# A change to a kernel

A Trainium2 kernel in raw Bass. Each change is traced through the code before it is run; then its result is given, and at the end why.

## The inputs

The reference program's inputs, by name, type and shape:

~~~text
x: float32 [8, 100, 512]
ctx_1024: float32 [8, 722, 512]
mask_Bx1x1xS2_ik0: int32 [8, 1, 1, 722]
g_xattn: float32 [2]
g_ffn: float32 [2]
L0_xattn_Wq: float32 [512, 512]
L0_xattn_Wk: float32 [512, 512]
L0_xattn_Wv: float32 [512, 512]
L0_xattn_Wp: float32 [512, 512]
L0_xattn_bp: float32 [512]
L0_xattn_ln_g: float32 [32]
L0_xattn_ln_b: float32 [32]
L0_ffn_gate_weight: float32 [32, 512]
L0_ffn_e_score_correction_bias: float32 [32]
L0_ffn_experts_gate_up: float32 [32, 512, 512]
L0_ffn_experts_down: float32 [32, 512, 256]
L0_ffn_shared_gate_w: float32 [512, 512]
L0_ffn_shared_up_w: float32 [512, 512]
L0_ffn_shared_down_w: float32 [512, 512]
L1_xattn_Wq: float32 [512, 512]
L1_xattn_bq: float32 [512]
L1_xattn_Wk: float32 [512, 512]
L1_xattn_bk: float32 [512]
L1_xattn_Wv: float32 [512, 512]
L1_xattn_bv: float32 [512]
L1_xattn_Wo: float32 [512, 512]
L1_xattn_bo: float32 [512]
L1_ffn_w_router: float32 [8, 512]
L1_ffn_w_gate: float32 [1024, 512]
L1_ffn_w_down: float32 [8, 512, 1024]
~~~

## The kernel

This version passes the check below. Parts that the changes do not touch are left out, as marked.

~~~python
from contextlib import ExitStack
import concourse.bass as bass
from concourse import mybir
F32 = mybir.dt.float32
F32R = mybir.dt.float32r
I32 = mybir.dt.int32
ALU = mybir.AluOpType
ACT = mybir.ActivationFunctionType
AX = mybir.AxisListType.X
P = 128
B, SQ, SK, D = 8, 100, 722, 512
NT = B * SQ
NK = D // P
H = 16
HD = D // H
GH = P // HD
NG = H // GH
# ... lines 18 to 20 left out
KOFF = 512 - KHALF[0]
LN_EPS = 1e-5
L0_SCALE = 8.0 / HD
L1_SCALE = float(1.0 / (HD ** 0.5))
NEG = 1e9
E0, I0, TOP0, GRP0, TOPG0 = 32, 256, 6, 8, 4
MB0 = (NT * TOP0 + E0 * (P - 1)) // P
W0_SCALE = 2.5
E1, HID1, TOP1 = 8, 1024, 2
NI1 = HID1 // P
CAP1 = -(-NT * 5 // (E1 * 4))
C_LNG, C_LNB, C_BK, C_BQ, C_BV, C_GX, C_GF = 0, 1, 2, 6, 10, 14, 16
NCOLS = 18
PRIMED = 1
def prime(eng, *sems):
    for s in sems:
        eng.sem_inc(s, PRIMED)
class Chain:
    def __init__(self, eng, sem):
        self.eng, self.sem, self.n = eng, sem, 0
    def step(self, ins):
        self.n += 1
        ins.then_inc(self.sem, 1)
        self.eng.wait_ge(self.sem, self.n)
# ... lines 45 to 48 left out
def project_context(nc, sem, A, S):
    with ExitStack() as ctx:
        sb = lambda name, shape, dt=F32: ctx.enter_context(nc.sbuf_tensor(name, shape, dt))
# ... lines 52 to 60 left out
        mask_raw = sb("mask_raw", [P, SK], I32)
# ... lines 62 to 67 left out
        kst = [[sb(f"kst{L}_{part}", [P, SK], F32R) for part in "hl"] for L in range(2)]
# ... lines 69 to 73 left out
        row = slice(KOFF, KOFF + SK)
# ... lines 75 to 95 left out
        def _(sp):
            prime(sp, *k_stored, *v_stored)
            for i, n in enumerate(w_names):
# ... lines 99 to 103 left out
            with sp.Fori(0, B // 2) as it:
                for par in range(2):
                    n = it * 2 + par
                    sp.wait_ge(k1f_done, n * NK + PRIMED)
                    sp.dma_start(mask_raw[:], A["mask"][bass.ds(n, 1), :].broadcast_to([P, SK])).then_inc(mask_in, 16)
# ... lines 109 to 126 left out
        def _(pe):
            prime(pe, v_done)
            def product(out, wt, k, cols, first, last):
                wh, wl, xh, xl = wt
                nc.tensor.matmul(out, wh, xh, start=first, stop=False)
# ... lines 132 to 174 left out
        def _(act):
            prime(act, ln_done, *hi_done)
            for i, n in enumerate(w_names):
# ... lines 178 to 185 left out
            with act.Fori(0, B // 2) as it:
                for par in range(2):
# ... lines 188 to 190 left out
                    for m in range(NK):
                        r = n * NK + m
                        act.wait_ge(k0_done, r + 1)
                        nc.scalar.activation(sq[:], psK[0][:, row], ACT.Square).then_inc(sq_done, 1)
# ... lines 195 to 197 left out
                        nc.scalar.activation(lnv[:], psR[:, row], ACT.Ln, bias=S["eps"][:, 0:1]).then_inc(ln_done, 1)
# ... lines 199 to 205 left out
        def _(pool):
            prime(pool, *lo_done)
# ... lines 208 to 223 left out
        def _(dve):
            prime(dve, k0n_done, k1f_done, *v_copied)
            link = Chain(dve, dch).step
            dve.wait_ge(w_in[0], 16)
            heads = w_raw[:, 0].rearrange("p c (h d) -> p (c h) d", d=HD)
            link(nc.vector.tensor_reduce(w_mean[:], heads, axis=AX, op=ALU.add))
            link(nc.vector.tensor_scalar(w_mean[:], w_mean[:], 1.0 / HD, None, ALU.mult))
            nc.vector.tensor_tensor(heads, heads, w_mean[:].unsqueeze(2).broadcast_to([P, NK * H, HD]), ALU.subtract).then_inc(w_hid, 1)
            for i, n in enumerate(w_names):
                dve.wait_ge(w_hid, i + 2)
                nc.vector.tensor_tensor(w_lo[n][:], w_raw[:, i % 2], w_hi[n][:], ALU.subtract).then_inc(w_ready, 1)
            with dve.Fori(0, B // 2) as it:
                for par in range(2):
# ... lines 237 to 240 left out
                    for m in range(NK):
# ... lines 242 to 251 left out
                        nc.vector.tensor_tensor(k0n[:], psK[0][:, row], lnv[:], ALU.mult).then_inc(k0n_done, 1)
# ... lines 253 to 255 left out
                        nc.vector.tensor_scalar(k0f[:], k0n[:], S["cols"][:, C_LNG:C_LNG + 1], S["cols"][:, C_LNB:C_LNB + 1],
                                                ALU.mult, ALU.add).then_inc(k0f_done, 1)
                        dve.wait_ge(k1_done, r + 1)
                        dve.wait_ge(lo_done[1], r + PRIMED)
                        nc.vector.scalar_tensor_tensor(k1f[:], psK[1][:, row], S["cols"][:, C_BK + m:C_BK + m + 1], keep[:],
                                                       ALU.add, ALU.mult).then_inc(k1f_done, 1)
                        v_out(3 * m + 2)
def norm_and_transpose(nc, sem, tag, S, T, ps_t):
# ... lines 264 to 268 left out
    def vector(dve, link):
# ... lines 270 to 276 left out
        nc.vector.tensor_scalar(var, mv[:, :, 1], LN_EPS, None, ALU.add).then_inc(mv_done, 1)
# ... lines 278 to 280 left out
        link(nc.vector.tensor_tensor(t, y, y, ALU.mult))
        link(nc.vector.tensor_tensor(t, t, var, ALU.mult))
        link(nc.vector.tensor_scalar(t, t, -0.5, 1.5, ALU.mult, ALU.add))
        link(nc.vector.tensor_tensor(t, t, y, ALU.mult))
        for b in range(B):
            nc.vector.tensor_scalar(xn[:, b, :], x[:, b, :], mv[:, b, 0:1], t[:, b:b + 1], ALU.subtract, ALU.mult).then_inc(xn_done, 1)
# ... lines 287 to 306 left out
def norm_tiles(sb):
    return {"xn": sb("xn", [SQ, B, D]), "xT": sb("xT", [P, NK, NT]), "st": sb("bn_st", [SQ, B, 6]),
            "mv": sb("bn_mv", [SQ, B, 2]), "rs": sb("bn_rs", [SQ, 4 * B])}
def queries(nc, sem, L, A, S):
    HALF = NT // 2
    tag = f"q{L}"
    with ExitStack() as ctx:
        sb = lambda name, shape, dt=F32: ctx.enter_context(nc.sbuf_tensor(f"{tag}_{name}", shape, dt))
        ps = lambda name, shape: ctx.enter_context(nc.psum_tensor(f"{tag}_{name}", shape, F32))
# ... lines 316 to 335 left out
        def _(sp):
            sp.dma_start(wq[:], A[f"wT_q{L}"].rearrange("(c p) n -> p c n", p=P)).then_inc(w_in, 16)
            for i, (m, h) in enumerate(steps):
                sp.wait_ge(lo_done, i + 1)
                sp.wait_ge(hi_done, i + 1)
                for part, t in enumerate((q_hi, q_lo)):
# ... lines 342 to 345 left out
        def _(pe):
# ... lines 347 to 354 left out
            for i, (m, h) in enumerate(steps):
# ... lines 356 to 364 left out
        def _(act):
# ... lines 366 to 383 left out
        def _(dve):
            link = Chain(dve, dch).step
            dve.wait_ge(w_in, 16)
            if L == 0:
                heads = wq[:].rearrange("p c (h d) -> p (c h) d", d=HD)
                link(nc.vector.tensor_reduce(w_mean[:], heads, axis=AX, op=ALU.add))
                link(nc.vector.tensor_scalar(w_mean[:], w_mean[:], 1.0 / HD, None, ALU.mult))
                link(nc.vector.tensor_scalar(gb[:], S["cols"][:, C_LNG:C_LNB + 1], L0_SCALE, None, ALU.mult))
                nc.vector.tensor_tensor(heads, heads, w_mean[:].unsqueeze(2).broadcast_to([P, NK * H, HD]), ALU.subtract).then_inc(w_done, 1)
# ... lines 393 to 395 left out
            for i, (m, h) in enumerate(steps):
# ... lines 397 to 399 left out
                if L == 0:
                    dve.wait_ge(rstd_done, i + 1)
                    link(nc.vector.tensor_tensor(qn[:, i % 2], ps_q[i % 2][:, 0:HALF], lnv[:, i % 2], ALU.mult))
                    nc.vector.tensor_scalar(qf[:, i % 2], qn[:, i % 2], gb[:, 0:1], gb[:, 1:2], ALU.mult, ALU.add).then_inc(qf_done, 1)
                else:
                    dve.wait_ge(q_done, i + 1)
                    nc.vector.tensor_scalar(qf[:, i % 2], ps_q[i % 2][:, 0:HALF], S["cols"][:, C_BQ + m:C_BQ + m + 1], -L1_SCALE,
                                            ALU.add, ALU.mult).then_inc(qf_done, 1)
# ... lines 408 to 411 left out
def attention(nc, sem, L, A, S):
    tag = f"a{L}"
    with ExitStack() as ctx:
        sb = lambda name, shape, dt=F32: ctx.enter_context(nc.sbuf_tensor(f"{tag}_{name}", shape, dt))
        ps = lambda name, shape: ctx.enter_context(nc.psum_tensor(f"{tag}_{name}", shape, F32))
        k_st = [sb(f"k_st{i}", [3 * HD, GH, SK], F32R) for i in range(NG)]
        q_st = [sb(f"q_st{i}", [3 * HD, GH, SQ], F32R) for i in range(NG)]
# ... lines 419 to 422 left out
        mask_raw = sb("mask_raw", [SQ, SK], I32) if L else None
# ... lines 424 to 426 left out
        rsum = sb("rsum", [SQ, 2, GH])
        rinv = sb("rinv", [SQ, GH])
# ... lines 429 to 433 left out
        row = slice(KOFF, KOFF + SK)
# ... lines 435 to 447 left out
        def bodies(eng, body):
            body(0, first=True)
# ... lines 450 to 453 left out
        def _(sp):
            with sp.Fori(0, B) as b:
                if L:
                    sp.wait_ge(mask_done, b + PRIMED)
                    sp.dma_start(mask_raw[:], A["mask"][bass.ds(b, 1), :].broadcast_to([SQ, SK])).then_inc(mask_in, 16)
                for g in range(NG):
                    sp.wait_ge(rt_done[g], b + PRIMED)
                    for quad, (qp, kp) in enumerate(((0, 0), (0, 1), (1, 0))):
                        rows = slice(quad * HD, (quad + 1) * HD)
                        sp.dma_start(q_st[g][rows].bitcast(F32), S["Q"][qp, g * P:(g + 1) * P, bass.ds(b * SQ, SQ)]
# ... lines 464 to 470 left out
        def _(pe):
            prime(pe, *rt_done)
            def body(b, first=False, last=False):
                def scores(i):
                    n, g = b * H + i, i % H // GH
                    if i % GH == 0:
                        pe.wait_ge(loaded[g], (b + i // H + 1) * 16 * LOADS)
                    if not (first and i < 2):
                        pe.wait_ge(max_done if L else exp_done, n - 1)
                    for col, w, at in key_halves():
                        ins = nc.tensor.matmul(psS[i % 2][0:SQ, at:at + w], q_st[g][:, i % GH, :],
                                               k_st[g][:, i % GH, col:col + w], start=True, stop=True)
# ... lines 483 to 492 left out
                def values(i):
                    n, g, j = b * H + i, i % H // GH, i % GH
                    pe.wait_ge(tv_out, n + 1 + PRIMED)
                    pe.wait_ge(ts_out, n + 1 + PRIMED)
                    if j == 0 and not (first and g < 2):
                        pe.wait_ge(normed, b * NG + (i // GH - 1))
# ... lines 499 to 506 left out
                if first:
                    scores(0)
                    scores(1)
                for i in range(H):
# ... lines 511 to 513 left out
                    if not (first and i == 0):
                        values(i - 1)
                    if i % GH == 1 and not (first and i == 1):
                        sums_transpose(i // GH - 1)
# ... lines 518 to 523 left out
        def _(act):
            prime(act, ts_out)
            def body(b, first=False, last=False):
                def second_part(i):
                    n = b * H + i
                    act.wait_ge(t_done, n + 1)
                    if not (first and i < 2):
                        act.wait_ge(pv_done, n - 1)
                    nc.scalar.copy(probT[i % 2][:, CV * SQ:], psT[1][:, 0:(KC - CV) * SQ]).then_inc(ts_out, 1)
                for i in range(H):
                    n, g = b * H + i, i // GH
                    act.wait_ge(max_done, n + 1)
                    if not (first and i < 2):
                        act.wait_ge(t_done, n - 1)
                    if i % GH == 0 and not (first and g < 2):
                        act.wait_ge(rinv_done, b * NG + (g - 1))
                    src = scored[i % 4][:] if L else psS[i % 2][0:SQ, row]
                    nc.scalar.activation(prob[i % 2][:, 0:SK], src, ACT.Exp, bias=nmax[:, i % 4:i % 4 + 1], scale=-1.0 if L else 1.0,
                                         accum_out=rsum[:, g % 2, i % GH:i % GH + 1]).then_inc(exp_done, 1)
                    if not (first and i == 0):
# ... lines 544 to 548 left out
        def _(dve):
            prime(dve, mask_done, tv_out)
            for t in prob:
                nc.vector.memset(t[:, SK:], 0.0).then_inc(zeroed, 1)
            def body(b, first=False, last=False):
                def mask(after):
# ... lines 555 to 557 left out
                    nc.vector.tensor_scalar(masked[:], mask_raw[:], 0.0, NEG, ALU.is_equal, ALU.mult).then_inc(mask_done, 1)
                    dve.wait_ge(mask_done, b + (after + 1 + PRIMED))
                def row_max(i):
                    n = b * H + i
                    dve.wait_ge(s_done, n + 1)
                    if not (first and i < 4):
                        dve.wait_ge(exp_done, n - 3)
                    out = nmax[:, i % 4:i % 4 + 1]
                    if L:
                        nc.vector.memset(wait_here[:, i % 2:i % 2 + 1], 0.0)
                        nc.vector.tensor_tensor_reduce(out=scored[i % 4][:], in0=psS[i % 2][0:SQ, row], in1=masked[:], scale=1.0,
                                                       scalar=3.0e38, op0=ALU.add, op1=ALU.min, accum_out=out).then_inc(max_done, 1)
                    else:
                        nc.vector.tensor_reduce(out, psS[i % 2][0:SQ, row], axis=AX, op=ALU.max, negate=True).then_inc(max_done, 1)
                def first_part(i):
                    n = b * H + i
                    dve.wait_ge(t_done, n + 1)
                    if not (first and i < 2):
                        dve.wait_ge(pv_done, n - 1)
                    nc.vector.tensor_copy(probT[i % 2][:, 0:CV * SQ], psT[0][:, 0:CV * SQ]).then_inc(tv_out, 1)
                def reciprocal_sums(g):
                    G = b * NG + g
                    dve.wait_ge(exp_done, b * H + (g + 1) * GH)
                    nc.vector.reciprocal(rinv[:], rsum[:, g % 2, :]).then_inc(rinv_done, 1)
                    dve.wait_ge(rinv_done, G + 1)
                    nc.vector.tensor_copy(rep[:].rearrange("p (h d) -> p h d", h=GH),
                                          rinv[:].unsqueeze(2).broadcast_to([SQ, GH, HD])).then_inc(rep_done, 1)
                def normalise(g):
# ... lines 586 to 589 left out
                    out = S["attnT"][:, g % NG, bass.ds(b * SQ + g // NG * SQ, SQ)]
                    nc.vector.tensor_tensor(out, psO[g % 2][:, 0:SQ], rinvT[:], ALU.mult).then_inc(normed, 1)
                if first:
# ... lines 593 to 596 left out
                for i in range(H):
# ... lines 598 to 602 left out
                    if i % GH == GH - 1:
                        reciprocal_sums(i // GH)
                    if i % GH == 2 and not (first and i == 2):
                        normalise(i // GH - 1)
# ... lines 607 to 609 left out
            if L:
                dve.wait_ge(normed, B * NG)
                for k in range(NK):
                    nc.vector.tensor_scalar(S["attnT"][:, k, :], S["attnT"][:, k, :], S["cols"][:, C_BV + k:C_BV + k + 1], None, ALU.add)\
                        .then_inc(bv_done, 1)
def output(nc, sem, L, A, S):
    tag = f"o{L}"
    with ExitStack() as ctx:
        sb = lambda name, shape, dt=F32: ctx.enter_context(nc.sbuf_tensor(f"{tag}_{name}", shape, dt))
        wo, bias, t = sb("wo", [P, NK, D]), sb("bias", [SQ, D]), sb("t", [SQ, 2, D])
        psY = [ctx.enter_context(nc.psum_tensor(f"{tag}_y{i}", [P, 512], F32)) for i in range(B)]
# ... lines 621 to 623 left out
        def _(sp):
            sp.dma_start(wo[:], A[f"wT_o{L}"].rearrange("(c p) n -> p c n", p=P)).then_inc(w_in, 16)
            sp.dma_start(bias[:], A[f"bo{L}"].broadcast_to([SQ, D])).then_inc(w_in, 16)
        @block.tensor
        def _(pe):
            pe.wait_ge(w_in, 32)
            for b in range(B):
                for k in range(NK):
                    ins = nc.tensor.matmul(psY[b][0:SQ, :], S["attnT"][:, k, b * SQ:(b + 1) * SQ], wo[:, k, :], start=k == 0, stop=k == NK - 1)
                ins.then_inc(y_done, 1)
        @block.vector
        def _(dve):
            link = Chain(dve, dch).step
            dve.wait_ge(w_in, 32)
            for b in range(B):
                dve.wait_ge(y_done, b + 1)
                link(nc.vector.tensor_tensor(t[:, b % 2], psY[b][0:SQ, :], bias[:], ALU.add))
                nc.vector.scalar_tensor_tensor(S["x"][:, b, :], t[:, b % 2], S["gates"][0:SQ, L:L + 1], S["x"][:, b, :],
                                               ALU.mult, ALU.add).then_inc(x_done, 1)
            dve.wait_ge(x_done, B)
def top_k(nc, link, vals, n, k, mx, gt, eq, ca, cb, cnt, sel):
    for b in range(B):
        ins = nc.vector.max(mx[:, b, :], vals[:, b, :])
    link(ins)
    thr = mx[:, :, k - 1:k].broadcast_to([SQ, B, n])
    nc.vector.tensor_tensor(gt, vals, thr, ALU.is_gt)
    link(nc.vector.tensor_tensor(eq, vals, thr, ALU.is_equal))
    src, dst, d = eq, ca, 1
    while d < n:
        nc.vector.tensor_copy(dst[:, :, 0:d], src[:, :, 0:d])
        link(nc.vector.tensor_tensor(dst[:, :, d:n], src[:, :, d:n], src[:, :, 0:n - d], ALU.add))
        src, dst, d = dst, (cb if dst is ca else ca), 2 * d
    link(nc.vector.tensor_reduce(cnt, gt, axis=AX, op=ALU.add))
    link(nc.vector.tensor_tensor(dst, src, cnt.unsqueeze(2).broadcast_to([SQ, B, n]), ALU.add))
    link(nc.vector.scalar_tensor_tensor(dst, dst, float(k), eq, ALU.is_le, ALU.mult))
    link(nc.vector.tensor_tensor(sel, dst, gt, ALU.add))
def positions(nc, dve, link, sh, pos, tot, cnt_e, ps_pos, ps_tot):
    view = lambda t: t[0:SQ, 0:B * sh[2]].rearrange("p (b e) -> p b e", b=B)
    link(nc.vector.tensor_copy(pos, view(ps_pos)))
    link(nc.vector.tensor_copy(tot, view(ps_tot)))
    for b in range(1, B):
        link(nc.vector.tensor_tensor(pos[:, b:, :], pos[:, b:, :], tot[:, b - 1:b, :].broadcast_to([SQ, B - b, sh[2]]), ALU.add))
    link(nc.vector.tensor_reduce(cnt_e, tot.rearrange("p b e -> p e b"), axis=AX, op=ALU.add))
def blocks(eng, first, end, step):
    n = end - first
    with eng.Fori(0, n // 2) as it:
        for i in range(2):
            step(it * 2 + (first + i), it + (first + i) // 2, (first + i) % 2)
    if n % 2:
        step(end - 1, (end - 1) // 2, (end - 1) % 2)
def experts(nc, sem, L, A, S, out):
    tag = f"f{L}"
# ... lines 676 to 681 stand in the diff
    with ExitStack() as ctx:
        sb = lambda name, shape, dt=F32: ctx.enter_context(nc.sbuf_tensor(f"{tag}_{name}", shape, dt))
        bank = lambda name: ctx.enter_context(nc.psum_tensor(f"{tag}_{name}", [P, 512], F32))
        T = norm_tiles(sb)
        xT, xn = T["xT"], T["xn"]
        gate_w = sb("gate_w", [P, NK, E])
        sc, gt, eq, ca, cb, sel, pos, tot = (sb(n, sh) for n in ("sc", "gt", "eq", "ca", "cb", "sel", "pos", "tot"))
# ... lines 689 to 702 stand in the diff
        up_w = [sb(f"up_w{i}", [P, NK, UB * 512]) for i in range(2 - L)]
        dn_w = [sb(f"dn_w{i}", [P, HC, D]) for i in range(2)]
        sg = sb("sg", [P, I0]) if L == 0 else None
        hid = [sb(f"hid{i}", [P, HC * P]) for i in range(2)]
        hidT = [sb(f"hidT{i}", [P, HC, P]) for i in range(2)]
        yw = [sb(f"yw{i}", [P, D]) for i in range(2)]
        acc = sb("acc", [SQ, B, D])
        zero, wait_here = sb("zero", [P, D]), sb("wait_here", [1, 2])
        if L == 0:
            e_bias = sb("e_bias", [SQ, E0])
            sfc = sb("sfc", sh)
            gsc, gsel = sb("gsc", [SQ, B, GRP0]), sb("gsel", [SQ, B, GRP0])
# ... lines 715 to 730 stand in the diff
        hT_half, waited = sem(tag + "_hT_half"), sem(tag + "_waited")
        added = sem(tag + "_added")
        acc_in, x_done, stored = sem(tag + "_acc_in"), sem(tag + "_x"), sem(tag + "_stored")
        if L == 0:
            sh_in, sg_done, su_done, sh_done, shg_out, shy_done, shy_out = \
                (sem(f"{tag}_sh{n}") for n in ("in", "g", "u", "h", "go", "y", "yo"))
        n_vector, n_scalar, n_tensor, xT_done = norm_and_transpose(nc, sem, tag, S, T, [psX, psY])
# ... lines 738 to 740 left out
        def _(sp):
            sp.dma_start(gate_w[:], A[f"routerT{L}"].rearrange("(c p) n -> p c n", p=P)).then_inc(r_in, 16)
            if L == 0:
                sp.dma_start(e_bias[:], A["e_bias"].broadcast_to([SQ, E0])).then_inc(r_in, 16)
                sp.dma_start(sh_up[:], A["sh_up"]).then_inc(sh_in, 16)
# ... lines 746 to 751 stand in the diff
            sp.wait_ge(T["xn_done"], B)
            sp.dma_start(x_rows[0:NT, :].rearrange("(b t) d -> t b d", t=SQ), xn[:]).then_inc(x_stored, 16)
            if L:
                for b in range(B):
                    sp.dma_start(acc_rows[b * SQ:(b + 1) * SQ, :], zero[0:SQ, :]).then_inc(acc_set, 16)
            def expert(t):
                return sp.value_load(expert_i[0:1, bass.ds(t, 1)], min_val=0, max_val=E0 - 1) if L == 0 else t
            def load_up(e, i):
                sp.dma_start(up_w[i][:], A["gu"][e]).then_inc(up_in[i], 16)
            def load_dn(e, i):
# ... lines 762 to 777 stand in the diff
                    sp.wait_ge(up_done, t - 1)
                    load_up(e, i)
                sp.wait_ge(dn_done, t - 1)
                load_dn(e, i)
            blocks(sp, 2, NB, load)
            sp.wait_ge(scattered, 16 * NB)
            sp.dma_start(acc[:], acc_rows[0:NT, :].rearrange("(b t) d -> t b d", t=SQ)).then_inc(acc_in, 16)
# ... lines 785 to 790 left out
        def _(pe):
# ... lines 792 to 794 left out
            for b in range(B):
                for k in range(NK):
                    ins = nc.tensor.matmul(ps8[0:SQ, b * E:(b + 1) * E], xT[:, k, b * SQ:(b + 1) * SQ], gate_w[:, k, :],
                                           start=k == 0, stop=k == NK - 1)
            ins.then_inc(logit_done, 1)
            if L == 0:
                pe.wait_ge(sh_in, 32)
                for u, (j, h) in enumerate(sh_units):
# ... lines 803 to 812 left out
            nc.tensor.matmul(psX[0:SQ, 0:B * E], S["upto"][:], flat, start=True, stop=True)
            nc.tensor.matmul(psY[0:SQ, 0:B * E], S["ones"][:], flat, start=True, stop=True).then_inc(pos_done, 1)
            if L == 0:
                pe.wait_ge(sh_done, len(sh_units))
                for b in range(B):
                    if b >= 2:
                        pe.wait_ge(shy_out, b - 1)
                    for j in range(NK):
                        ins = nc.tensor.matmul(psU[b % 2][0:SQ, :], sh_h[:, j, b * SQ:(b + 1) * SQ], sh_dn[:, j, :],
# ... lines 822 to 833 stand in the diff
                for k in range(NK):
                    ins = nc.tensor.transpose(psX[:, k * P:(k + 1) * P], xg[i][:, k * P:(k + 1) * P], S["ident"][:])
                ins.then_inc(xtr_done, 1)
            def up(t, c, i):
                pe.wait_ge(xT_out, t + 1 + PRIMED)
                if L == 0:
                    pe.wait_ge(up_in[i], (c + 1) * 16)
                pe.wait_ge((h_done, silu_done)[L], t + PRIMED)
# ... lines 842 to 846 left out
            def h_transpose(t, c, i):
                pe.wait_ge((h_done, silu_done)[L], t + 1 + PRIMED)
# ... lines 849 to 851 left out
                ins.then_inc(htr_done, 1)
            def down(t, c, i):
                pe.wait_ge(hT_out, t + 1 + PRIMED)
                pe.wait_ge(dn_in[i], (c + 1) * 16)
                pe.wait_ge(yw_done, t + PRIMED)
# ... lines 857 to 880 stand in the diff
            prime(act, xT_out, hT_out, silu_done)
            n_scalar(act)
            act.wait_ge((logit_done, lm_done)[L], 1)
            if L == 0:
                nc.scalar.activation(sc[:], ps8[0:SQ, 0:B * E0].rearrange("p (b e) -> p b e", b=B), ACT.Exp, scale=-1.0).then_inc(exp_done, 1)
                for u, (j, h) in enumerate(sh_units):
# ... lines 887 to 895 left out
            else:
                nc.scalar.activation(sc[:], sc[:], ACT.Exp).then_inc(exp_done, 1)
            def x_out(t, c, i):
                act.wait_ge(xtr_done, t + 1)
                nc.scalar.copy(xgT[i][:].rearrange("p c t -> p (c t)"), psX[:]).then_inc(xT_out, 1)
            def step(t, c, i, x_too=True):
                act.wait_ge(up_done, t + 1)
                if L == 0:
                    act.wait_ge(h_done, t + PRIMED)
                    nc.scalar.activation(sg[:], psU[0][:, 0:I0], ACT.Silu).then_inc(silu_done, 1)
                else:
                    nc.scalar.activation(hid[i][:, 0:512], psU[0][:], ACT.Silu).then_inc(h_done, 1)
                    nc.scalar.activation(hid[i][:, 512:1024], psU[1][:], ACT.Silu).then_inc(silu_done, 1)
                if x_too:
                    x_out(t + 1, c + i, 1 - i)
                act.wait_ge(htr_done, t + 1)
                hT = hidT[i][:].rearrange("p c t -> p (c t)")
                if L == 0:
                    nc.scalar.copy(hT, psH[0][:, 0:HC * P]).then_inc(hT_out, 1)
                else:
                    nc.scalar.copy(hT[:, 0:512], psH[0][:]).then_inc(hT_half, 1)
                    nc.scalar.copy(hT[:, 512:1024], psH[1][:]).then_inc(hT_out, 1)
            x_out(0, 0, 0)
            blocks(act, 0, NB - 1, step)
            step(NB - 1, (NB - 1) // 2, (NB - 1) % 2, x_too=False)
        @block.gpsimd
        def _(pool):
            prime(pool, added, waited)
            nc.gpsimd.memset(zero[:], 0.0).then_inc(zeroed, 1)
            if L == 0:
                for u, (j, h) in enumerate(sh_units):
# ... lines 927 to 934 stand in the diff
                    pool.wait_ge(xtr_done, t - 1)
                pool.wait_ge(waited, t + PRIMED)
                nc.gpsimd.tensor_tensor(wait_here[:, 0:1], zero[0:1, 0:1], zero[0:1, 0:1], ALU.add).then_inc(waited, 1)
                nc.gpsimd.indirect_dma_start(xg[i][:], None, x_rows[:, :], bass.IndirectOffsetOnAxis(ap=g_row[i][:, 0:1], axis=0))\
                    .then_inc(gathered[i], 16)
            def scatter(t, c, i):
                pool.wait_ge(yw_done, t + 1 + PRIMED)
# ... lines 942 to 944 left out
                nc.gpsimd.tensor_tensor(wait_here[:, 1:2], zero[0:1, 0:1], zero[0:1, 0:1], ALU.add).then_inc(added, 1)
                nc.gpsimd.indirect_dma_start(acc_rows[:, :], bass.IndirectOffsetOnAxis(ap=s_row[i][:, 0:1], axis=0), yw[i][:], None,
                                             compute_op=ALU.add).then_inc(scattered, 16)
            def step(t, c, i, gather_too=True):
                if gather_too:
                    gather(t + 2, c + 1, i)
# ... lines 951 to 971 stand in the diff
                link(nc.vector.tensor_scalar(sc[:], sc[:], 1.0, None, ALU.add))
                link(nc.vector.reciprocal(sc[:], sc[:]))
                link(nc.vector.tensor_tensor(sfc[:], sc[:], e_bias[:].unsqueeze(1).broadcast_to(sh), ALU.add))
                gs = E0 // GRP0
                link(nc.vector.tensor_reduce(gsc[:], sfc[:].rearrange("p b (g s) -> p b g s", s=gs), axis=AX, op=ALU.max))
                g8 = lambda t: t[:, :, 0:GRP0]
                top_k(nc, link, gsc[:], GRP0, TOPG0, mx, g8(gt), g8(eq), g8(ca), g8(cb), cnt[:], gsel[:])
                by_group = sfc[:].rearrange("p b (g s) -> p (b g) s", s=gs)
                link(nc.vector.tensor_tensor(by_group, by_group, gsel[:].rearrange("p b g -> p (b g)").unsqueeze(2)
                                             .broadcast_to([SQ, B * GRP0, gs]), ALU.mult))
                top_k(nc, link, sfc[:], E0, TOP0, mx, gt[:], eq[:], ca[:], cb[:], cnt[:], sel[:])
            else:
                dve.wait_ge(logit_done, 1)
                link(nc.vector.tensor_copy(sc[:], ps8[0:SQ, 0:B * E1].rearrange("p (b e) -> p b e", b=B)))
                link(nc.vector.tensor_reduce(cnt[:], sc[:], axis=AX, op=ALU.max))
                nc.vector.tensor_tensor(sc[:], sc[:], cnt[:].unsqueeze(2).broadcast_to(sh), ALU.subtract).then_inc(lm_done, 1)
                dve.wait_ge(exp_done, 1)
                link(nc.vector.tensor_reduce(cnt[:], sc[:], axis=AX, op=ALU.add))
                link(nc.vector.reciprocal(cnt[:], cnt[:]))
                link(nc.vector.tensor_tensor(sc[:], sc[:], cnt[:].unsqueeze(2).broadcast_to(sh), ALU.mult))
                top_k(nc, link, sc[:], E1, TOP1, mx, gt[:], eq[:], ca[:], cb[:], cnt[:], sel[:])
            nc.vector.tensor_copy(gt[:], sel[:]).then_inc(sel_done, 1)
            dve.wait_ge(pos_done, 1)
# ... lines 995 to 1008 stand in the diff
                link(nc.vector.tensor_scalar(nblk[:], cnt_e[:], 0.0, None, ALU.is_gt))
                for j in range(1, -(-NT // P)):
                    link(nc.vector.scalar_tensor_tensor(nblk[:], cnt_e[:], float(j * P), nblk[:], ALU.is_gt, ALU.add))
                src, dst, d = nblk, base, 1
                while d < E:
                    nc.vector.tensor_copy(dst[:, 0:d], src[:, 0:d])
                    link(nc.vector.tensor_tensor(dst[:, d:], src[:, d:], src[:, 0:E - d], ALU.add))
                    src, dst, d = dst, (base2 if dst is base else base), 2 * d
                first = dst
                link(nc.vector.tensor_tensor(oh2[:], bno, ones_b(src[:]), ALU.is_ge))
                link(nc.vector.tensor_tensor(first[:], src[:], nblk[:], ALU.subtract))
                link(nc.vector.tensor_tensor(oh[:], bno, ones_b(first[:]), ALU.is_ge))
                link(nc.vector.tensor_tensor(oh[:], oh[:], oh2[:], ALU.subtract))
# ... lines 1022 to 1078 stand in the diff
                nc.vector.scalar_tensor_tensor(S["x"][:, b, :], acc[:, b, :], S["gates"][0:SQ, 2 + L:3 + L], S["x"][:, b, :],
                                               ALU.mult, ALU.add).then_inc(x_done, 1)
            dve.wait_ge(x_done, B)
# ... lines 1082 to 1088 stand in the diff
            sp.dma_start(S["cols"][:], A["cols"]).then_inc(c_in, 16)
            sp.dma_start(S["x"][:], A["x"].rearrange("b t d -> t b d")).then_inc(x_in, 16)
            sp.wait_ge(x_in, 16)
        @block.scalar
        def _(act):
# ... lines 1094 to 1097 left out
        def _(dve):
# ... lines 1099 to 1104 left out
            for j in range(GH):
                nc.vector.memset(S["head_mean"][j * HD:(j + 1) * HD, j * HD:(j + 1) * HD], 1.0 / HD).then_inc(c_done, 1)
        @block.gpsimd
        def _(pool):
            pool.wait_ge(z_done, 4)
            nc.gpsimd.affine_select(out=S["ident"][:], in_=S["ident"][:], compare_op=ALU.not_equal, fill=1.0, base=0,
# ... lines 1111 to 1128 stand in the diff
        layer_sems = []
        def sem(name):
            layer_sems.append(nc.alloc_semaphore(name=name))
            return layer_sems[-1]
        dram = lambda name, shape, dt: nc.dram_tensor(name, shape, dt, kind="Internal").ap()
        S = {
            "x": sb("x_sb", [SQ, B, D]), "cols": sb("cols_sb", [P, NCOLS]), "gates": sb("gates", [P, 4]),
            "ident": sb("ident", [P, P]), "head_mean": sb("head_mean", [P, P]), "eps": sb("eps", [P, 1]),
            "ones": sb("ones", [SQ, SQ]), "upto": sb("upto", [SQ, SQ]), "attnT": sb("attnT", [P, NK, NT]),
            "K": [dram(f"scr_k{L}", [2, D, B, SK], F32) for L in range(2)],
# ... lines 1139 to 1145 stand in the diff
        for L in range(2):
            queries(nc, sem, L, A, S)
            attention(nc, sem, L, A, S)
            output(nc, sem, L, A, S)
            experts(nc, sem, L, A, S, out)
# ... lines 1151 to 1154 left out
def lay_out(i):
# ... lines 1156 to 1162 left out
    for L in range(2):
# ... lines 1164 to 1168 left out
    a["cols"] = np.concatenate([np.tile(i["L0_xattn_ln_g"], GH)[:, None], np.tile(i["L0_xattn_ln_b"], GH)[:, None],
                                col(i["L1_xattn_bk"]), col(i["L1_xattn_bq"]), col(i["L1_xattn_bv"]),
                                np.tile(i["g_xattn"], (P, 1)), np.tile(i["g_ffn"], (P, 1))], axis=1)
# ... lines 1172 to 1179 left out
    a["wd1"] = i["L1_ffn_w_down"].reshape(E1, D, NI1, P).transpose(0, 3, 2, 1)
# ... lines 1181 to 1191 left out
~~~

## The check

Each version is built for the chip and then run in the instruction-level simulator with its race detector on. The run must end, and the outputs must be finite and agree with the reference within bounds. A version can fail by a data race, a semaphore race, a deadlock, NaN or inf, wrong values, a read of memory that it has not written, or a refusal by the build. The simulator fills memory that was never written with NaN and refuses most reads of bytes that still belong to an earlier tile. The race detector takes semaphore waits and drains, with what follows from them, as order. Queue order serves between TensorE's matmuls and transposes, except in the row-tile case below; on another engine it does not order a compute instruction's write after an earlier compute instruction's read, whatever the distance. It also counts as data races, when nothing orders them, two engines on one PSUM bank and 32-partition quadrant, reads included; two matmuls from different row tiles of one tiling mode into one bank and quadrant; and two Pool instructions in which different Q7 cores both read or both write the same 16 partitions, the cores being counted from each operand's start partition. A wait on an engine's compute instruction covers its earlier compute instructions. Most reads of SBUF or PSUM bytes last written under another tensor's name are refused, padding included.

## Change 1, to the kernel above

~~~diff
--- before.py
+++ after.py
@@ -676,6 +676,8 @@
     HALF = NT // 2
     E = (E0, E1)[L]
     NB = (MB0, E1)[L]
+    TOP = (TOP0, TOP1)[L]
+    FIRST = 2
     HC = (I0 // P, NI1)[L]
     UB = (1, 2)[L]
     sh = [SQ, B, E]
@@ -689,14 +691,15 @@
         mx, cnt = sb("mx", [SQ, B, 8]), sb("cnt", [SQ, B])
         cnt_e, nblk, base, base2 = (sb(n, [SQ, E]) for n in ("cnt_e", "nblk", "base", "base2"))
         block_no, oh, oh2 = sb("block_no", [SQ, NB]), sb("oh", [SQ, NB, E]), sb("oh2", [SQ, NB, E])
-        block_at = sb("block_at", [SQ, NB])
         expert_f, expert_i = sb("expert_f", [SQ, NB]), sb("expert_i", [SQ, NB], I32)
-        slot_w = sb("slot_w", [SQ, B, 2, E])
-        picked = sb("picked", [SQ, B * 2, E])
-        tok = [sb(f"tok{i}", [SQ, B, 4]) for i in range(2)]
-        onehot = [sb(f"onehot{i}", [SQ, B, P]) for i in range(2)]
-        info = sb("info", [P, NB, 3])
-        row_f, row_i = sb("row_f", [P, 1]), sb("row_i", [P, NB], I32)
+        slot = sb("slot", sh)
+        slot8 = sb("slot8", [SQ, B, 8])
+        is_slot = sb("is_slot", [SQ, B, TOP, E])
+        entry = sb("entry", [SQ, B, TOP, 2])
+        unused, at_f = sb("unused", [SQ, B, TOP]), sb("at_f", [SQ, B, TOP])
+        at_row = sb("at_row", [SQ, B * TOP], I32)
+        empty = sb("empty", [P, NB, 2])
+        info = sb("info", [P, NB, 2])
         g_row, s_row = ([sb(f"{n}{i}", [P, 1], I32) for i in range(2)] for n in ("g_row", "s_row"))
         xg = [sb(f"xg{i}", [P, D]) for i in range(2)]
         xgT = [sb(f"xgT{i}", [P, NK, P]) for i in range(2)]
@@ -715,16 +718,17 @@
             sh_up, sh_dn = sb("sh_up", [P, NK, 4 * I0]), sb("sh_dn", [P, NK, D])
             sh_g, sh_u = sb("sh_g", [P, 2, HALF]), sb("sh_u", [P, 2, HALF])
             sh_h = sb("sh_h", [P, NK, NT])
-        x_rows, acc_rows = S["x_rows"], S["acc_rows"]
-        psX, psI, psY = bank("x"), bank("i"), bank("y")
+        x_rows, acc_rows, table = S["x_rows"], S["acc_rows"], S["table"][L]
+        row_of = info[:].bitcast(I32)
+        psX, psY = bank("x"), bank("y")
         psU, psH = [bank(f"u{i}") for i in range(2)], [bank(f"h{i}") for i in range(2)]
         ps8 = bank("r")
         r_in, dch = sem(tag + "_r_in"), sem(tag + "_dch")
         logit_done, exp_done, sel_done, pos_done, lm_done, base_done = (sem(f"{tag}_{n}") for n in ("logit", "exp", "sel", "pos", "lm", "base"))
         up_in, dn_in = ([sem(f"{tag}_{n}{i}") for i in range(2)] for n in ("up_in", "dn_in"))
         x_stored, acc_set, zeroed = sem(tag + "_x_stored"), sem(tag + "_acc_set"), sem(tag + "_zeroed")
-        picked_done, tok_done, onehot_done = sem(tag + "_picked"), sem(tag + "_tok"), sem(tag + "_onehot")
-        ids_done, info_done, row_done, idx_done = (sem(f"{tag}_{n}") for n in ("ids", "info", "row", "idx"))
+        empty_done, filled, entry_done = sem(tag + "_empty"), sem(tag + "_filled"), sem(tag + "_entry")
+        entered, info_in, idx_done = sem(tag + "_entered"), [sem(f"{tag}_info{i}") for i in range(2)], sem(tag + "_idx")
         gathered, scattered = [sem(f"{tag}_gath{i}") for i in range(2)], sem(tag + "_scat")
         xtr_done, xT_out, up_done, silu_done, h_done = (sem(f"{tag}_{n}") for n in ("xtr", "xTo", "up", "silu", "h"))
         htr_done, hT_out, dn_done, yw_done = (sem(f"{tag}_{n}") for n in ("htr", "hTo", "dn", "yw"))
@@ -746,6 +750,8 @@
                 sp.dma_start(sh_dn[:], A["sh_dn"]).then_inc(sh_in, 16)
             else:
                 sp.dma_start(up_w[0][:], A["wgT1"].rearrange("(c p) n -> p c n", p=P)).then_inc(up_in[0], 16)
+            sp.wait_ge(empty_done, 2)
+            sp.dma_start(table[0:NB * P, :].rearrange("(t p) c -> p t c", p=P), empty[:]).then_inc(filled, 16)
             sp.wait_ge(zeroed, 1)
             sp.dma_start(x_rows[NT:NT + P, :], zero[:]).then_inc(x_stored, 16)
             sp.dma_start(acc_rows[NT:NT + P, :], zero[:]).then_inc(acc_set, 16)
@@ -762,16 +768,18 @@
                 sp.dma_start(dn_w[i][:], A[("dn", "wd1")[L]][e]).then_inc(dn_in[i], 16)
             if L == 0:
                 sp.wait_ge(base_done, 1)
-                for t in range(2):
-                    e = expert(t)
+            for t in range(2):
+                e = expert(t)
+                if L == 0:
                     load_up(e, t)
-                    load_dn(e, t)
+                load_dn(e, t)
+            sp.wait_ge(entered, 16 * B * TOP)
+            for i, (t0, t1) in enumerate(((0, FIRST), (FIRST, NB))):
+                sp.dma_start(info[:, t0:t1, :], table[t0 * P:t1 * P, :].rearrange("(t p) c -> p t c", p=P)).then_inc(info_in[i], 16)
+            if L == 0:
                 for b in range(B):
                     sp.wait_ge(shy_out, b + 1)
                     sp.dma_start(acc_rows[b * SQ:(b + 1) * SQ, :], acc[:, b, :]).then_inc(acc_set, 16)
-            else:
-                for t in range(2):
-                    load_dn(t, t)
             def load(t, c, i):
                 e = expert(t)
                 if L == 0:
@@ -822,12 +830,6 @@
                                                start=j == 0, stop=j == NK - 1)
                     ins.then_inc(shy_done, 1)
                 pe.wait_ge(shy_out, B)
-            def ids(t, c, i):
-                pe.wait_ge(onehot_done, t + 1)
-                pe.wait_ge(info_done, t + PRIMED)
-                for b in range(B):
-                    ins = nc.tensor.matmul(psI[:, 0:3], onehot[i][:, b, :], tok[i][:, b, 1:4], start=b == 0, stop=b == B - 1)
-                ins.then_inc(ids_done, 1)
             def x_transpose(t, c, i):
                 pe.wait_ge(gathered[i], (c + 1) * 16)
                 pe.wait_ge(xT_out, t + PRIMED)
@@ -857,24 +859,19 @@
                 for j in range(HC):
                     ins = nc.tensor.matmul(psY[:], hidT[i][:, j, :], dn_w[i][:, j, :], start=j == 0, stop=j == HC - 1)
                 ins.then_inc(dn_done, 1)
-            def step(t, c, i, first=False, ids_too=True, x_too=True):
+            def step(t, c, i, first=False, x_too=True):
                 up(t, c, i)
-                if ids_too:
-                    ids(t + 2, c + 1, i)
+                if x_too:
+                    x_transpose(t + 1, c + i, 1 - i)
                 if not first:
                     down(t - 1, c + i - 1, 1 - i)
-                if x_too:
-                    x_transpose(t + 1, c + i, 1 - i)
                 h_transpose(t, c, i)
             if L:
                 pe.wait_ge(up_in[0], 16)
-            ids(0, 0, 0)
-            ids(1, 0, 1)
             x_transpose(0, 0, 0)
             step(0, 0, 0, first=True)
-            blocks(pe, 1, NB - 2, step)
-            step(NB - 2, (NB - 2) // 2, NB % 2, ids_too=False)
-            step(NB - 1, (NB - 1) // 2, (NB - 1) % 2, ids_too=False, x_too=False)
+            blocks(pe, 1, NB - 1, step)
+            step(NB - 1, (NB - 1) // 2, (NB - 1) % 2, x_too=False)
             down(NB - 1, (NB - 1) // 2, (NB - 1) % 2)
         @block.scalar
         def _(act):
@@ -927,8 +924,14 @@
                     pool.wait_ge(shg_out, u + 1)
                     pool.wait_ge(lm_done, u + 1)
                     nc.gpsimd.tensor_tensor(sh_h[:, j, h * HALF:(h + 1) * HALF], sh_g[:, u % 2], sh_u[:, u % 2], ALU.mult).then_inc(sh_done, 1)
+            pool.wait_ge(filled, 16)
+            pool.wait_ge(entry_done, 3)
+            for b in range(B):
+                for k in range(TOP):
+                    j = b * TOP + k
+                    nc.gpsimd.indirect_dma_start(table[:, :], bass.IndirectOffsetOnAxis(ap=at_row[:, j:j + 1], axis=0), entry[:, b, k, :], None)\
+                        .then_inc(entered, 16)
             pool.wait_ge(x_stored, 32)
-            pool.wait_ge(acc_set, 16 * (B + 1))
             def gather(t, c, i):
                 pool.wait_ge(idx_done, t + 1)
                 if not isinstance(t, int):
@@ -951,21 +954,19 @@
                 scatter(t, c, i)
             gather(0, 0, 0)
             gather(1, 0, 1)
+            pool.wait_ge(acc_set, 16 * (B + 1))
             step(0, 0, 0)
             blocks(pool, 1, NB - 2, step)
             for t in (NB - 2, NB - 1):
                 scatter(t, t // 2, t % 2)
         @block.vector
         def _(dve):
-            prime(dve, info_done, yw_done, h_done)
+            prime(dve, yw_done, h_done)
             link = Chain(dve, dch).step
             n_vector(dve, link)
             link(nc.vector.tensor_copy(block_no[:], S["iota"][0:SQ, 0:NB]))
-            nc.vector.tensor_scalar(block_at[:], block_no[:], float(P), None, ALU.mult)
-            for t in tok:
-                nc.vector.tensor_copy(t[:, :, 2:3], S["token"][:].unsqueeze(2))
-                ins = nc.vector.memset(t[:, :, 3:4], 1.0)
-            link(ins)
+            nc.vector.memset(empty[:, :, 0:1], 0.0).then_inc(empty_done, 1)
+            nc.vector.tensor_copy(empty[:].bitcast(I32)[:, :, 1:2], S["spare"][:, 0:1].unsqueeze(1).broadcast_to([P, NB, 1])).then_inc(empty_done, 1)
             if L == 0:
                 dve.wait_ge(exp_done, 1)
                 dve.wait_ge(r_in, 32)
@@ -995,14 +996,13 @@
             positions(nc, dve, link, sh, pos[:], tot[:], cnt_e[:], psX, psY)
             if L:
                 link(nc.vector.scalar_tensor_tensor(sel[:], pos[:], float(CAP1), sel[:], ALU.is_le, ALU.mult))
-            weight = slot_w[:, :, 1, :]
             link(nc.vector.tensor_tensor(sc[:], sel[:], sc[:], ALU.mult))
             link(nc.vector.tensor_reduce(cnt[:], sc[:], axis=AX, op=ALU.add))
             link(nc.vector.tensor_scalar(cnt[:], cnt[:], (1e-20, 1e-6)[L], None, ALU.add))
             link(nc.vector.reciprocal(cnt[:], cnt[:]))
             if L == 0:
                 link(nc.vector.tensor_scalar(cnt[:], cnt[:], W0_SCALE, None, ALU.mult))
-            link(nc.vector.tensor_tensor(weight, sc[:], cnt[:].unsqueeze(2).broadcast_to(sh), ALU.mult))
+            link(nc.vector.tensor_tensor(sc[:], sc[:], cnt[:].unsqueeze(2).broadcast_to(sh), ALU.mult))
             ones_b = lambda t: t.unsqueeze(1).broadcast_to([SQ, NB, E])
             bno = block_no[:].unsqueeze(2).broadcast_to([SQ, NB, E])
             if L == 0:
@@ -1022,57 +1022,52 @@
                 link(nc.vector.tensor_tensor(oh2[:], oh[:], ones_b(S["iota"][0:SQ, 0:E]), ALU.mult))
                 link(nc.vector.tensor_reduce(expert_f[:], oh2[:], axis=AX, op=ALU.add))
                 nc.vector.tensor_copy(expert_i[:], expert_f[:]).then_inc(base_done, 1)
+                first_block = first[:].unsqueeze(1).broadcast_to(sh)
             else:
-                first = base
-                link(nc.vector.tensor_copy(first[:], S["iota"][0:SQ, 0:E]))
-                link(nc.vector.tensor_tensor(oh[:], bno, ones_b(first[:]), ALU.is_equal))
-            link(nc.vector.scalar_tensor_tensor(pos[:], first[:].unsqueeze(1).broadcast_to(sh), float(P), pos[:], ALU.mult, ALU.add))
-            link(nc.vector.tensor_tensor(slot_w[:, :, 0, :], pos[:], sel[:], ALU.mult))
-            def slots(t, c, i):
-                nc.vector.tensor_tensor(picked[:], slot_w[:].rearrange("p b s e -> p (b s) e"),
-                                        oh[:, bass.ds(t, 1), :].broadcast_to([SQ, B * 2, E]), ALU.mult).then_inc(picked_done, 1)
-                dve.wait_ge(picked_done, t + 1)
-                nc.vector.tensor_reduce(tok[i][:, :, 0:2], picked[:].rearrange("p (b s) e -> p b s e", s=2), axis=AX, op=ALU.add)\
-                    .then_inc(tok_done, 1)
-                dve.wait_ge(tok_done, t + 1)
-                nc.vector.scalar_tensor_tensor(onehot[i][:], S["iota1"][0:SQ, :].unsqueeze(1).broadcast_to([SQ, B, P]),
-                                               block_at[:, bass.ds(t, 1)], tok[i][:, :, 0:1].broadcast_to([SQ, B, P]),
-                                               ALU.add, ALU.is_equal).then_inc(onehot_done, 1)
+                first_block = S["iota"][0:SQ, 0:E].unsqueeze(1).broadcast_to(sh)
+            link(nc.vector.scalar_tensor_tensor(pos[:], first_block, float(P), pos[:], ALU.mult, ALU.add))
+            link(nc.vector.tensor_tensor(slot[:], pos[:], sel[:], ALU.mult))
+            for b in range(B):
+                ins = nc.vector.max(slot8[:, b, :], slot[:, b, :])
+            link(ins)
+            big = [SQ, B, TOP, E]
+            link(nc.vector.tensor_tensor(is_slot[:], slot[:].unsqueeze(2).broadcast_to(big),
+                                         slot8[:, :, 0:TOP].unsqueeze(3).broadcast_to(big), ALU.is_equal))
+            link(nc.vector.tensor_tensor(is_slot[:], is_slot[:], sc[:].unsqueeze(2).broadcast_to(big), ALU.mult))
+            nc.vector.tensor_reduce(entry[:, :, :, 0], is_slot[:], axis=AX, op=ALU.add).then_inc(entry_done, 1)
+            nc.vector.tensor_copy(entry[:].bitcast(I32)[:, :, :, 1], S["token"][:].unsqueeze(2).broadcast_to([SQ, B, TOP])).then_inc(entry_done, 1)
+            for k in range(TOP):
+                ins = nc.vector.tensor_scalar(unused[:, :, k:k + 1], S["token"][:].unsqueeze(2), float(NB * P + k * NT + 1), None, ALU.add)
+            link(ins)
+            link(nc.vector.scalar_tensor_tensor(unused[:], slot8[:, :, 0:TOP], 0.0, unused[:], ALU.is_equal, ALU.mult))
+            link(nc.vector.tensor_tensor(at_f[:], unused[:], slot8[:, :, 0:TOP], ALU.add))
+            nc.vector.tensor_scalar(at_row[:], at_f[:].rearrange("p b k -> p (b k)"), -1.0, None, ALU.add).then_inc(entry_done, 1)
             def rows(t, c, i):
-                dve.wait_ge(ids_done, t + 1)
-                nc.vector.tensor_copy(info[:, bass.ds(t, 1), :], psI[:, 0:3].unsqueeze(1)).then_inc(info_done, 1)
-                dve.wait_ge(info_done, t + 1 + PRIMED)
-                nc.vector.scalar_tensor_tensor(row_f[:], info[:, bass.ds(t, 1), 2], S["spare"][:, 1:2], info[:, bass.ds(t, 1), 1],
-                                               ALU.mult, ALU.add).then_inc(row_done, 1)
-                dve.wait_ge(row_done, t + 1)
-                nc.vector.tensor_scalar(row_i[:, bass.ds(t, 1)], row_f[:], S["spare"][:, 0:1], None, ALU.add)
-                nc.vector.tensor_scalar(g_row[i][:], row_f[:], S["spare"][:, 0:1], None, ALU.add).then_inc(idx_done, 1)
+                nc.vector.tensor_copy(g_row[i][:], row_of[:, bass.ds(t, 1), 1]).then_inc(idx_done, 1)
             def hidden(t, c, i):
                 dve.wait_ge(silu_done, t + 1 + PRIMED)
                 nc.vector.tensor_tensor(hid[i][:], sg[:], psU[0][:, I0:2 * I0], ALU.mult).then_inc(h_done, 1)
             def weighted(t, c, i):
                 dve.wait_ge(dn_done, t + 1)
                 dve.wait_ge(added, t + PRIMED)
-                nc.vector.tensor_copy(s_row[i][:], row_i[:, bass.ds(t, 1)])
+                nc.vector.tensor_copy(s_row[i][:], row_of[:, bass.ds(t, 1), 1])
                 nc.vector.tensor_scalar(yw[i][:], psY[:], info[:, bass.ds(t, 1), 0], None, ALU.mult).then_inc(yw_done, 1)
-            def step(t, c, i, first=False, rows_too=True, slots_too=True):
+            def step(t, c, i, first=False, rows_too=True):
                 if L == 0:
                     hidden(t, c, i)
                 if rows_too:
+                    dve.wait_ge(xT_out, t + 1 + PRIMED)
                     rows(t + 2, c + 1, i)
                 if not first:
                     weighted(t - 1, c + i - 1, 1 - i)
-                if slots_too:
-                    slots(t + 3, c + 1 + i, 1 - i)
-            slots(0, 0, 0)
+            dve.wait_ge(info_in[0], 16)
             rows(0, 0, 0)
-            slots(1, 0, 1)
             rows(1, 0, 1)
-            slots(2, 1, 0)
+            dve.wait_ge(info_in[1], 16)
             step(0, 0, 0, first=True)
-            blocks(dve, 1, NB - 3, step)
-            for t in (NB - 3, NB - 2, NB - 1):
-                step(t, t // 2, t % 2, rows_too=t < NB - 2, slots_too=False)
+            blocks(dve, 1, NB - 2, step)
+            for t in (NB - 2, NB - 1):
+                step(t, t // 2, t % 2, rows_too=False)
             weighted(NB - 1, (NB - 1) // 2, (NB - 1) % 2)
             dve.wait_ge(acc_in, 16)
             for b in range(B):
@@ -1082,7 +1077,7 @@
 def setup(nc, sem, A, S):
     x_in, c_in, g_done = sem("st_x_in"), sem("st_c_in"), sem("st_g")
     z_done, c_done, i_done = sem("st_z"), sem("st_c"), sem("st_i")
-    with (nc.sbuf_tensor("iota_i", [P, 2, P], I32) as iota_i, nc.sbuf_tensor("token_i", [P, B], I32) as token_i,
+    with (nc.sbuf_tensor("iota_i", [P, P], I32) as iota_i, nc.sbuf_tensor("token_i", [P, B], I32) as token_i,
           nc.sbuf_tensor("spare_i", [P, 1], I32) as spare_i, nc.Block() as block):
         @block.sync
         def _(sp):
@@ -1111,18 +1106,14 @@
                                     pattern=[[-1, P]], channel_multiplier=1).then_inc(c_done, 1)
             nc.gpsimd.affine_select(out=S["upto"][:], in_=S["upto"][:], compare_op=ALU.is_ge, fill=0.0, base=0,
                                     pattern=[[1, SQ]], channel_multiplier=-1).then_inc(c_done, 1)
-            nc.gpsimd.iota(iota_i[:, 0, :], pattern=[[1, P]], base=0, channel_multiplier=0).then_inc(i_done, 1)
-            nc.gpsimd.iota(iota_i[:, 1, :], pattern=[[1, P]], base=1, channel_multiplier=0).then_inc(i_done, 1)
+            nc.gpsimd.iota(iota_i[:], pattern=[[1, P]], base=0, channel_multiplier=0).then_inc(i_done, 1)
             nc.gpsimd.iota(token_i[:], pattern=[[SQ, B]], base=0, channel_multiplier=1).then_inc(i_done, 1)
             nc.gpsimd.iota(spare_i[:], pattern=[[1, 1]], base=NT, channel_multiplier=1).then_inc(i_done, 1)
-            pool.wait_ge(i_done, 4)
-            nc.gpsimd.tensor_copy(S["iota"][:], iota_i[:, 0, :]).then_inc(c_done, 1)
-            nc.gpsimd.tensor_copy(S["iota1"][:], iota_i[:, 1, :]).then_inc(c_done, 1)
+            pool.wait_ge(i_done, 3)
+            nc.gpsimd.tensor_copy(S["iota"][:], iota_i[:]).then_inc(c_done, 1)
             nc.gpsimd.tensor_copy(S["token"][:], token_i[0:SQ, :]).then_inc(c_done, 1)
-            nc.gpsimd.tensor_copy(S["spare"][:, 0:1], spare_i[:]).then_inc(i_done, 1)
-            pool.wait_ge(i_done, 5)
-            nc.gpsimd.tensor_scalar(S["spare"][:, 1:2], S["spare"][:, 0:1], -1.0, 0.0, ALU.mult, ALU.add).then_inc(c_done, 1)
-            pool.wait_ge(c_done, 6 + GH)
+            nc.gpsimd.tensor_copy(S["spare"][:], spare_i[:]).then_inc(c_done, 1)
+            pool.wait_ge(c_done, 5 + GH)
 def build(nc, A, out):
     with ExitStack() as ctx:
         sb = lambda name, shape, dt=F32: ctx.enter_context(nc.sbuf_tensor(name, shape, dt))
@@ -1139,7 +1130,8 @@
             "V": [dram(f"scr_v{L}", [B, SK, D], F32) for L in range(2)],
             "Q": dram("scr_q", [2, D, NT], F32),
             "x_rows": dram("scr_x", [NT + P, D], F32), "acc_rows": dram("scr_acc", [NT + P, D], F32),
-            "iota": sb("iota", [P, P]), "iota1": sb("iota1", [P, P]), "token": sb("token", [SQ, B]), "spare": sb("spare", [P, 2]),
+            "table": [dram(f"scr_table{L}", [(MB0, E1)[L] * P + (TOP0, TOP1)[L] * NT, 2], F32) for L in range(2)],
+            "iota": sb("iota", [P, P]), "token": sb("token", [SQ, B]), "spare": sb("spare", [P, 1]),
         }
         setup(nc, sem, A, S)
         project_context(nc, sem, A, S)
~~~

### Trace

1. Inventory, in diff order.
   - Constants `TOP`, `FIRST`.
   - SBUF: `block_at`, `slot_w`, `picked`, `tok`, `onehot`, `row_f`, `row_i` go. `slot`, `slot8`, `is_slot`, `entry`, `unused`, `at_f`, `at_row`, `empty` come, and `info` becomes [P, NB, 2].
   - Bank `psI` goes. Six semaphores go and six come.
   - SP: fills `table`, loads `info` in two parts, merges the first expert loads.
   - PE: `ids` goes; `x_transpose(t+1)` moves ahead of `down(t-1)`; loop ends change.
   - Pool: B*TOP indirect writes into `table`; the `acc_set` wait moves below two gathers.
   - DVE: fills `empty`, computes entries, shortens `rows`, drops `slots`.
   - Setup: `iota1` and the second `spare` column go; counts change. DRAM `table` per layer is added.

2. Numbers. MB0 = (4800 + 32*127)//128 = 69, so L0 has NB=69, TOP=6, E=32; L1 has NB=8, TOP=2, E=8. Per partition at L0 the removed tiles exceed the added ones (`onehot` 8192 B and `slot_w`+`picked` 4096 B against `is_slot` 6144 B, `slot` 1024 B and small ones). PSUM drops to seven banks. Space closes.

3. Setup counts. `i_done` gets three iotas, and `pool.wait_ge(i_done, 3)` matches. `c_done` gets two affine_selects, three copies and GH=4 memsets from DVE: 9 = 5+GH. The spare copy now carries `c_done`, so it stays covered by the last wait.

4. `empty`: the memset writes column 0, the copy writes 800+p as int32 into column 1, from `spare` [P,1] viewed as [P,NB,1]. Each increments `empty_done`; SP waits 2. The columns share no byte. Is SP blocked by something that needs SP? DVE reaches these after `n_vector`, whose printed inputs are `S["x"]`; no cycle shows.

5. Slot arithmetic. `pos` counts from 1; slot = first*128 + pos for chosen experts, else 0. `slot8` holds the 8 largest, of which TOP are used. At L0 six are non-zero. At L1 a dropped choice (pos > 125) gives 0, and `unused` supplies NB*P + k*NT + token + 1. The largest row after -1 is 8832 + 5*800 + 799 = 13631, while the table has 8832+4800 = 13632 rows: in bounds. All values stay far below 2^24, so VectorE's fp32 arithmetic is exact. For a zero slot `is_slot` matches unselected experts, whose `sc` is 0 after `sel * sc`; finite, and that row is never read.

6. Operand forms. The `is_slot` instructions have three free dims plus the partition; the Trainium skill gives `s3s3d3_tt` three 3-D patterns and describes the partition as carried separately by the channel count, so three free dims fit. `nc.vector.max` sees 32 or 8 values. `row_of` is a bitcast of `info`, the same tensor. Integer bits stored as F32 are subnormals; `table`, `entry` and `info` are all F32, so no DMA casts.

7. DVE links there. `max` over b is linked by its last; `is_slot` twice linked; the reduce into `entry[..., 0]` and the copy into `[..., 1]` are disjoint, each with `entry_done`; the `unused` loop is linked by its last, then two links, then `at_row` as the third increment. Pool's `entry_done >= 3` covers all.

8. Table order. Pool waits `filled >= 16` before writing, SP waits `entered >= 16*B*TOP` (768, 256) before reading. That total can only be reached when every DMA has completed. Could the 48 writes, unordered among themselves, collide? Slots are unique per (token, expert), and unused rows are unique per (token, k); each DMA names distinct rows, so actual bytes are disjoint. Whether the detector takes an indirect destination as its actual rows or as the whole `table[:, :]` is not printed. This is the open risk.

9. `info` coverage: parts 0:2 and 2:NB on separate semaphores, rows 0..NB*P all filled. DVE waits `info_in[0]` before `rows(0)` and `info_in[1]` before step 0, hence before `rows(2)` and any `weighted`.

10. `g_row` reuse. `rows(t+2)` overwrites `g_row[i]` read by gather t. The new `dve.wait_ge(xT_out, t + 1 + PRIMED)` means x_out(t) finished, after xtr(t), after gathered(t). At t=0 it needs 2: x_out(0). For L1's last, `rows(7)` at t=5 needs x_out(5). Gather with an integer t skips its `xtr_done` wait: gather(2) needs `idx_done >= 3`, thus rows(2), thus x_out(0), thus `xg[0]` has been read. Gather(7) is covered likewise by x_out(5).

11. `row_i` goes; `weighted` reads `row_of`, which nothing rewrites. The `yw`/`s_row` reuse still uses `added`, unchanged.

12. PE reorder, deadlock question. At step t `x_transpose(t+1)` needs gather(t+1), in Pool step t-1, after scatter(t-2). That needs weighted(t-2), in DVE step t-1, which needs down(t-2), issued in PE step t-1: earlier. Gather(t+1) also needs rows(t+1), DVE step t-1, needing x_out(t-1), ACT step t-2. No cycle. First trip: x_transpose(1) needs gathered[1] and x_out(0), both independent of h_transpose(0). Then down(t-1) needs hT_out(t-1), ACT's previous step. ACT's x_out(t+1) precedes its wait on htr(t), and PE now supplies both in that order.

13. Loop ends. PE blocks 1..NB-2 transpose up to NB-1; DVE blocks 1..NB-3 make rows up to NB-1; Pool gathers up to NB-1. Parities: x_transpose at t=1 gets (2, 1, 0), correct.

14. Removed waits and PSUM. `ids` had kept x_transpose(0) behind the DVE reads of `psX` in `positions`. Now gathered[0] needs `idx_done`, after those reads on DVE. `psY` is written by down(0) still later. Overwriting `psX` for t+1 waits x_out(t).

15. SP and Pool startup. SP after `entered` loads `info`, then waits `shy_out`. Pool's entries come after `sh_done` work fed by PE and ACT, with no need of SP's later DMAs. `acc_set` = 16*9 is waited for before scatter 0, after gathers that read only `x_rows`. At L1 `load_dn` simply moves. No hang.

16. Weighing. No certain fault was found. The riskiest new access is the group of unordered indirect writes into `table`; distinct rows from `unused` and the slots close the real overlap, while a whole-tensor view in the detector would make it a data race. A pass is the likelier result.

Verdict before the run: it passes the check (chance of passing: 75 in 100).

### Result

The version passed the check.

## Why change 1 passed

A near version failed with a data race:

~~~text
RaceCondition: Single-core race (core 0)
WRITE(f1_g_row0) without proper synchronization with prior op READ(f1_g_row0) that updates f1_gath0 to 16, but this WRITE only waited on f1_gath0 >= 0 since its last clear or decrement (128 increments before that are not counted).
Prior Instruction I-8663 :  PL DMACopy out=[dt.float32@f1_xg0_set:[[512, 128], [1, 512]]] in=[dt.float32@scr_x_set:[[512, 928], [1, 512]], dt.int32@f1_g_row0_set:[[1, 128], [1, 1]], R[Pool_last_index_8661]] queue=qPoolDynamic mode=Copy oob_is_err=True cce_op=AluOpType.bypass single_packet=False ant_dge_precooked=False  update:S[f1_gath0]+=16
[cut]
~~~

From that version to this one:

~~~diff
--- before.py
+++ after.py
@@ -1057,6 +1057,5 @@
                     hidden(t, c, i)
                 if rows_too:
-                    if not first:
-                        dve.wait_ge(xT_out, t + 1 + PRIMED)
+                    dve.wait_ge(xT_out, t + 1 + PRIMED)
                     rows(t + 2, c + 1, i)
                 if not first:
~~~

The place most easily broken is the reuse of `g_row[0]`. In step 0 DVE runs `rows(2, 1, 0)`, whose `tensor_copy` overwrites the indices that `gather(0, 0, 0)` reads.

Formerly `rows` waited on `ids_done`. `ids(2)` followed `up(0)` on PE, and `up(0)` waits for `xT_out`, hence for gather 0. The change deletes that chain.

Its substitute is `dve.wait_ge(xT_out, t + 1 + PRIMED)`. At t=0 this needs 2, which is the prime plus x_out(0). x_out(0) waits for `xtr_done`, and x_transpose(0) waits for `gathered[0]` at 16, so the indirect DMA has finished.

The near version skipped that wait when `first` was true. Its message names the DMACopy that reads `f1_g_row0` and a write that waited only for `f1_gath0 >= 0`. The writing instruction is cut off; it is likely the copy of `rows(2)`.

The prefix `f1` fits. At L=0 `hidden(0)` waits for `silu_done`, which follows `up(0)` and so x_out(0). At L=1 `hidden` is not called, and step 0 has no other wait before `rows(2)` that follows gather 0.

The rule comes from the message: a write must be ordered after the DMA's earlier read, here through its completion semaphore. The Trainium skill, on DMA, likewise makes the full count the proof of completion.

On a chip. No chip run of this version is shown, and a pass in the simulator leaves that open.

The trace in hindsight. Step 10 decided it: "At t=0 it needs 2: x_out(0)" is exactly the order that the near version lacked. Step 16 nevertheless ranked the `table` writes as the riskiest access. The result settles step 8's doubt for the simulator only: 48 indirect writes at L0 and 16 at L1, unordered among themselves, were accepted. It likewise settles for that build the operand forms of step 6. Step 11 on `s_row` reuse rested on left-out lines of `scatter`, and step 4's "no cycle shows" partly on left-out lines of `n_vector`.

To carry over. When a removed stage carried the wait that kept an index tile from being rewritten under an indirect DMA, check that its replacement also covers the peeled first iteration, in each layer variant, since a wait in one variant's extra stage may hide the gap.
